# A change to a kernel

A Trainium2 kernel in Tile. Each change is traced through the code before it is run; then its result is given, and at the end why.

## The inputs

From the reference program:

~~~python
kernel_name = 'mk_xattn_ffn_d4_seqx_r4_b090d6'
~~~

The reference program's inputs, by name, type and shape:

~~~text
x: float32 [2, 1024, 256]
ctx_1024: float32 [2, 77, 256]
fside_Bx16xSxS2_0: float32 [2, 16, 1024, 77]
mask_Bx1xS2_ik0: int32 [2, 1, 77]
mask_Bx1xSxS2_bf0: bool [2, 1, 1024, 77]
L0_xattn_Wq: float32 [1024, 256]
L0_xattn_bq: float32 [1024]
L0_xattn_Wk: float32 [1024, 256]
L0_xattn_bk: float32 [1024]
L0_xattn_Wv: float32 [1024, 256]
L0_xattn_bv: float32 [1024]
L0_xattn_Wo: float32 [256, 1024]
L0_xattn_bo: float32 [256]
L0_ffn_W_in: float32 [256, 1024]
L0_ffn_b_in: float32 [1024]
L0_ffn_W_out: float32 [1024, 256]
L0_ffn_b_out: float32 [256]
L1_xattn_Wq: float32 [256, 256]
L1_xattn_Wk: float32 [256, 256]
L1_xattn_Wv: float32 [256, 256]
L1_xattn_Wo: float32 [256, 256]
L1_xattn_W1: float32 [1024, 256]
L1_xattn_b1: float32 [1024]
L1_xattn_W2: float32 [256, 1024]
L1_xattn_b2: float32 [256]
L1_xattn_g1: float32 [256]
L1_xattn_be1: float32 [256]
L1_xattn_g2: float32 [256]
L1_xattn_be2: float32 [256]
L1_ffn_ln1_g: float32 [256]
L1_ffn_ln1_b: float32 [256]
L1_ffn_w_qkv: float32 [256, 768]
L1_ffn_b_qkv: float32 [768]
L1_ffn_w_o: float32 [256, 256]
L1_ffn_b_o: float32 [256]
L1_ffn_ln2_g: float32 [256]
L1_ffn_ln2_b: float32 [256]
L1_ffn_gate_w: float32 [256, 8]
L1_ffn_gate_b: float32 [8]
L1_ffn_W1: float32 [8, 256, 1024]
L1_ffn_b1: float32 [8, 1024]
L1_ffn_W2: float32 [8, 1024, 256]
L1_ffn_b2: float32 [8, 256]
L2_ffn_Wg: float32 [256, 8]
L2_ffn_bg: float32 [8]
L2_ffn_W1: float32 [8, 256, 1024]
L2_ffn_b1: float32 [8, 1024]
L2_ffn_W2: float32 [8, 1024, 256]
L2_ffn_b2: float32 [8, 256]
L3_xattn_wq: float32 [256, 256]
L3_xattn_bq: float32 [256]
L3_xattn_wk: float32 [256, 256]
L3_xattn_bk: float32 [256]
L3_xattn_wv: float32 [256, 256]
L3_xattn_bv: float32 [256]
L3_xattn_wo: float32 [256, 256]
L3_xattn_bo: float32 [256]
L3_ffn_Wr: float32 [256, 8]
L3_ffn_br: float32 [8]
L3_ffn_W1: float32 [8, 256, 1024]
L3_ffn_W2: float32 [8, 1024, 256]
~~~

## The kernel

This version passes the check below. Parts that the changes do not touch are left out, as marked.

~~~python
from contextlib import ExitStack
import concourse.bass as bass
import concourse.tile as tile
from concourse import bass_isa, mybir
from concourse.masks import make_identity
from concourse._compat import with_exitstack
F32 = mybir.dt.float32
F32R = mybir.dt.float32r
I32 = mybir.dt.int32
U8 = mybir.dt.uint8
AF = mybir.ActivationFunctionType
ALU = mybir.AluOpType
AX = mybir.AxisListType
PSUM = bass.MemoryType.PSUM
P = 128
B, S, D = 2, 1024, 256
SK = 77
T = B * S
NT = T // P
NB = 4
TB = T // NB
NC = D // P
FF = 1024
NF = FF // P
E = 8
EPS = 1e-5
MAGIC = 12582912.0
@with_exitstack
def tile_layers(ctx: ExitStack, tc: tile.TileContext, a, out: bass.AP):
    nc = tc.nc
    const = ctx.enter_context(tc.tile_pool(name="const", bufs=1))
    resid = ctx.enter_context(tc.tile_pool(name="resid", bufs=1))
    rowp = ctx.enter_context(tc.tile_pool(name="rows", bufs=3))
    wbig = ctx.enter_context(tc.tile_pool(name="wbig", bufs=4))
    small = ctx.enter_context(tc.tile_pool(name="small", bufs=2))
    x_sb = resid.tile([P, NT, D], F32, name="x_sb")
    z_sb = resid.tile([P, NT, D], F32, name="z_sb")
    zT = resid.tile([P, 2, NC, T], F32R, name="zT")
    def big(name):
        w = wbig.tile([P, 2 * FF], F32, tag="wbig", name="w_" + name)
        w = w.rearrange("p (c f) -> p c f", f=a[name].shape[-1])
        nc.sync.dma_start(w, a[name].rearrange("(c p) f -> p c f", p=P))
        return w
    def big_expert(name, e):
        w = wbig.tile([P, 2 * FF], F32, tag="wbig", name=f"w_{name}_{e}")
        w = w.rearrange("p (c f) -> p c f", f=a[name].shape[-1])
        nc.sync.dma_start(w, a[name][e].rearrange("(c p) f -> p c f", p=P))
        return w
    def mid(name, pool, **kw):
        k, n = a[name].shape
        w = pool.tile([P, k // P, n], F32, name="w_" + name, **kw)
        nc.sync.dma_start(w, a[name].rearrange("(c p) f -> p c f", p=P))
        return w
    def column(name):
        shape = list(a[name].shape)
        t = const.tile(shape, F32, name="c_" + name)
        nc.scalar.dma_start(t, a[name])
        return t
    def row(name, dtype=F32):
        n = a[name].shape[-1]
        t = rowp.tile([P, n], dtype, tag=f"row{n}", name="r_" + name)
        nc.scalar.dma_start(t, a[name].partition_broadcast(P))
        return t
# ... lines 64 to 67 left out
    ctxT = const.tile([P, NC, B * SK], F32, name="ctxT")
# ... lines 69 to 71 left out
    ident = const.tile([P, P], F32, name="ident")
    make_identity(nc, ident)
    rank = const.tile([P, E], F32, name="rank")
# ... lines 75 to 77 left out
    def f32(ap):
        return ap.bitcast(F32)
    def split(hi, lo, src):
        nc.scalar.copy(hi, src)
        nc.vector.tensor_sub(lo, src, f32(hi))
    def split_biased(hi, lo, src, bias):
        nc.scalar.activation(hi, src, AF.Identity, bias=bias)
        nc.vector.scalar_tensor_tensor(lo, src, bias, f32(hi), ALU.add, ALU.subtract)
    def split_tile(pool, src, name, **kw):
        w = pool.tile([P, 2] + list(src.shape[1:]), F32R, name=name, tag=name, **kw)
        split(w[:, 0], w[:, 1], src)
        return w
    def mm3(ps, pairs):
        steps = [m for (lh, ll), (rh, rl) in pairs for m in ((lh, rh), (lh, rl), (ll, rh))]
        for n, (l, r) in enumerate(steps):
            nc.tensor.matmul(ps, l, r, start=(n == 0), stop=(n == len(steps) - 1))
    def parts(w, *idx):
        return tuple(w[(slice(None), p) + idx] for p in range(2))
    def zparts(c, cols):
        return parts(zT, c, cols)
    def stats(src, tiles):
        n = len(tiles)
        mv = small.tile([P, n, 2], F32, tag="mv", name="mv", bufs=4)
        for j, t in enumerate(tiles):
            st = small.tile([P, 6], F32, tag="st", name="st", bufs=4)
            nc.vector.bn_stats(st, src[:, t, :])
            nc.vector.bn_aggr(mv[:, j, :], st)
        v = small.tile([P, n], F32, tag="var", name="var", bufs=4)
        nc.vector.tensor_scalar(v, mv[:, :, 1], EPS, None, ALU.add)
        y = small.tile([P, n], F32, tag="rstd", name="rstd", bufs=4)
        u = small.tile([P, n], F32, tag="rstd_u", name="rstd_u", bufs=4)
# ... lines 109 to 115 left out
        return mv, y
    def normalise(dst, src, t, j, st):
        mv, rstd = st
        nc.vector.tensor_scalar(
            dst, src[:, t, :], mv[:, j, 0:1], rstd[:, j : j + 1], ALU.subtract, ALU.mult
        )
    def flip(psum, src, i, evac):
        for c in range(NC):
            ps = psum.tile([P, TB], F32, tag="mm", name="ps_t")
            for j in range(4):
                nc.tensor.transpose(
                    ps[:, j * P : (j + 1) * P], src[:, j, c * P : (c + 1) * P], ident
                )
            evac(zparts(c, slice(i * TB, (i + 1) * TB)), ps, c)
    def layernorm_T(src, keep=None, g=None, b=None):
        with tc.tile_pool(name="ps_ln", bufs=3, space=PSUM) as psum, tc.tile_pool(
            name="ln", bufs=2
        ) as tmp:
            for i in range(NB):
                st = stats(src, range(4 * i, 4 * i + 4))
                if keep is None:
                    zb = tmp.tile([P, 4, D], F32, tag="zb", name="zb")
                else:
                    zb = keep[:, 4 * i : 4 * i + 4, :]
                for j in range(4):
                    normalise(zb[:, j, :], src, 4 * i + j, j, st)
                def plain(dst, ps, c):
                    split(*dst, ps)
                def affine(dst, ps, c):
                    t = tmp.tile([P, TB], F32, tag="aff", name="aff")
                    nc.vector.tensor_scalar(
                        t, ps, g[:, c : c + 1], b[:, c : c + 1], ALU.mult, ALU.add
                    )
                    split(*dst, t)
                flip(psum, zb, i, plain if g is None else affine)
    def add_row(dst, r):
        for t in range(NT):
            nc.gpsimd.tensor_add(dst[:, t, :], dst[:, t, :], r)
    bout0 = row("L0_b_out")
    with tc.tile_pool(name="l0", bufs=1) as l0, tc.tile_pool(
        name="l0ps", bufs=2, space=PSUM
    ) as ps0, tc.tile_pool(name="l0pk", bufs=1, space=PSUM) as psk:
        kT = l0.tile([P, NF, B * SK], F32, name="kT0")
        vT = l0.tile([P, NF, B * SK], F32, name="vT0")
        for dst, w, bias in ((kT, WkT, bk0), (vT, WvT, bv0)):
            for f in range(NF):
                ps = psk.tile([P, 512], F32, tag="mm", name="ps_kv")
# ... lines 163 to 170 left out
                nc.vector.tensor_scalar(
                    dst[:, f, :], ps[:, : B * SK], bias[:, f : f + 1], None, ALU.add
                )
        G = l0.tile([P, 2, NC, B * SK], F32R, name="G0")
        for c in range(NC):
            ps = psk.tile([P, 512], F32, tag="mm", name="ps_g")
# ... lines 177 to 188 left out
        for b in range(B):
            keys = slice(b * SK, (b + 1) * SK)
            ps = psk.tile([P, 512], F32, tag="mm", name="ps_vo")
            for f in range(NF):
# ... lines 193 to 195 left out
            vo = l0.tile([P, D], F32, tag="vo", name="vo", bufs=2)
            nc.scalar.dma_start(vo[SK : SK + 1, :], a["L0_bo"])
            vraw = l0.tile([P, D], F32, tag="vraw", name="vraw", bufs=2)
            nc.scalar.copy(vraw[:SK], ps[:SK, :D])
            psb = psk.tile([P, 512], F32, tag="mm", name="ps_bq")
# ... lines 201 to 204 left out
            bqk = l0.tile([P, 1], F32, tag="bqk", name="bqk", bufs=2)
            nc.vector.tensor_copy(bqk[:SK], psb[:SK, :1])
            sc = ps0.tile([P, S], F32, tag="sc", name="sc0", bufs=1)
            for h in range(2):
                cols = slice(b * S + h * 512, b * S + (h + 1) * 512)
                mm3(
                    sc[:SK, h * 512 : (h + 1) * 512],
                    [(parts(G, c, keys), zparts(c, cols)) for c in range(NC)],
                )
            mx = l0.tile([P, 1], F32, tag="mx", name="mx0", bufs=2)
            nc.vector.tensor_reduce(mx[:SK], sc[:SK], AX.X, ALU.max)
            top = l0.tile([P, 1], F32, tag="top", name="top0", bufs=2)
            nc.vector.tensor_add(top[:SK], mx[:SK], bqk[:SK])
            nb = l0.tile([P, 1], F32, tag="nb", name="nb0", bufs=2)
            nc.vector.tensor_scalar(nb[:SK], bqk[:SK], top[:SK], scale, ALU.subtract, ALU.mult)
            pr = l0.tile([P, S], F32, tag="pr", name="pr0", bufs=2)
            nc.gpsimd.memset(pr[64:P], 1.0)
            sm = l0.tile([P, 1], F32, tag="sm", name="sm0", bufs=2)
            nc.scalar.activation(
                pr[:SK], sc[:SK], AF.Exp, bias=nb[:SK], scale=scale, accum_out=sm[:SK]
            )
            nc.vector.reciprocal(sm[:SK], sm[:SK])
            nc.vector.tensor_scalar(vo[:SK], vraw[:SK], sm[:SK], None, ALU.mult)
            for t in range(0, NT // B, 2):
                po = ps0.tile([P, 2, D], F32, tag="po", name="po0")
# ... lines 230 to 239 left out
    def scales(s, inv, amax, top):
        nc.vector.tensor_scalar(amax, amax, 1e-8, None, ALU.max)
        nc.vector.reciprocal(s, amax)
        nc.vector.tensor_scalar(s, s, top, None, ALU.mult)
        nc.vector.tensor_scalar(inv, amax, 1.0 / top, None, ALU.mult)
    def whole_amax(parts_):
        m = small.tile([P, 1], F32, tag="am1", name="am1")
        nc.vector.tensor_reduce(m, parts_, AX.X, ALU.max)
        r = small.tile([P, 1], F32, tag="am2", name="am2")
        nc.gpsimd.partition_all_reduce(r, m, P, bass_isa.ReduceOp.max)
        return r
    def round_to(dst, src, s):
        nc.vector.tensor_scalar(dst, src, s, MAGIC, ALU.mult, ALU.add)
        nc.vector.tensor_scalar(dst, dst, MAGIC, None, ALU.subtract)
    with tc.tile_pool(name="f0", bufs=1) as f0, tc.tile_pool(
        name="f0ps", bufs=6, space=PSUM
    ) as psf:
        wam = f0.tile([P, NF], F32, name="wam")
        nc.vector.tensor_reduce(wam, Win_fd, AX.X, ALU.max, apply_absolute_value=True)
        ws = f0.tile([P, NF], F32, name="ws")
        wi = f0.tile([P, NF], F32, name="wi")
# ... lines 261 to 263 left out
        Win = wbig.tile([P, NC, FF], F32R, tag="wbig", name="Win_q")
        for c in range(NC):
            for h in range(2):
                ps = psf.tile([P, 512], F32, tag="mm", name="ps_w")
# ... lines 268 to 274 left out
        oam = f0.tile([P, NF], F32, name="oam")
        nc.vector.tensor_reduce(oam, Wout, AX.X, ALU.max, apply_absolute_value=True)
        os_ = f0.tile([P, NF], F32, name="os")
        oi = f0.tile([P, NF], F32, name="oi")
        scales(os_, oi, oam, 127.0)
        Woq = wbig.tile([P, NF, D], F32R, tag="wbig", name="Wout_q")
# ... lines 281 to 284 left out
        zam = f0.tile([P, NT], F32, name="zam")
# ... lines 286 to 297 left out
        xs = f0.tile([P, 1], F32, name="xs")
        xi = f0.tile([P, 1], F32, name="xi")
        scales(xs, xi, am, 32767.0)
        def rounded(dst, ps, c):
            t = f0.tile([P, TB], F32, tag="zr", name="zr", bufs=3)
            round_to(t, ps, xs)
            split(*dst, t)
        for i in range(NB):
            flip(psf, z_sb[:, 4 * i : 4 * i + 4, :], i, rounded)
        hs = f0.tile([P, NF], F32, name="hs")
        nc.vector.tensor_scalar(hs, wi, xi, None, ALU.mult)
        add_row(x_sb, bout0)
        hT = f0.tile([P, NF, T], F32, name="hT0")
        ham = f0.tile([P, NF], F32, name="ham")
        for f in range(NF):
            for i in range(NB):
                ps = psf.tile([P, 512], F32, tag="mm", name="ps_h")
# ... lines 315 to 333 left out
        qs = f0.tile([P, 1], F32, name="qs")
        qi = f0.tile([P, 1], F32, name="qi")
        scales(qs, qi, am, 32767.0)
        for i in range(2 * NB):
# ... lines 338 to 340 left out
            hq = f0.tile([P, 2, NF, 256], F32R, tag="hq", name="hq", bufs=1)
# ... lines 342 to 346 left out
            for j in range(2):
                po = psf.tile([P, 512], F32, tag="mm", name="ps_o")
# ... lines 349 to 360 left out
    def context_attention(res, wq, wk, wv, wo, bq, bk, bv, score, scale=1.0):
        with tc.tile_pool(name="ca", bufs=1) as ca, tc.tile_pool(
            name="cw", bufs=3
        ) as cw, tc.tile_pool(name="ca_s", bufs=2, space=PSUM) as ps_s, tc.tile_pool(
            name="ca_t", bufs=1, space=PSUM
        ) as ps_t, tc.tile_pool(name="ca_m", bufs=2, space=PSUM) as ps_m:
            head_mask = ca.tile([P, 8], F32, name="head_mask")
            nc.sync.dma_start(head_mask, a["head_mask"])
            key_mask = ca.tile([P, 3, 4], F32, name="key_mask")
# ... lines 370 to 372 left out
            kD = ca.tile([P, 2, 2, B, 8, SK], F32R, name="kD")
            for s in range(2):
                ps = ps_m.tile([P, 512], F32, tag="mm", name="ps_k")
# ... lines 376 to 383 left out
                ks = ca.tile([P, 2, B * SK], F32R, tag="ks", name="ks", bufs=2)
# ... lines 385 to 397 left out
            vD = ca.tile([P, B, 3, 4, 4, 17], F32, name="vD")
            ctxR = ca.tile([P, NC, B, 4, SK], F32, name="ctxR")
            for j in range(4):
                nc.gpsimd.tensor_copy(
                    ctxR[:, :, :, j, :], ctxT.rearrange("p c (b k) -> p c b k", b=B)
                )
            for b in range(B):
                for ch in range(3):
                    n = min(P, 4 * SK - ch * P)
                    ps = ps_m.tile([P, 512], F32, tag="mm", name="ps_v")
# ... lines 408 to 415 left out
                    vb = ca.tile([P, D], F32, tag="vb", name="vb", bufs=2)
                    if bv is None:
                        nc.scalar.copy(vb[:n], ps[:n, :D])
                    else:
                        nc.vector.tensor_add(vb[:n], ps[:n, :D], bv[:n])
                    mask = key_mask[:n, ch]
# ... lines 422 to 428 left out
            for i in range(NB):
                b = i // (NB // B)
                qT = cw.tile([P, 2, 2, TB], F32R, tag="qT", name="qTc", bufs=2)
                for s in range(2):
                    ps = ps_m.tile([P, 512], F32, tag="mm", name="ps_q")
                    mm3(
                        ps,
                        [
                            (parts(wqs, c, slice(s * P, (s + 1) * P)), zparts(c, slice(i * TB, (i + 1) * TB)))
                            for c in range(NC)
                        ],
                    )
                    if bq is None:
                        split(qT[:, 0, s], qT[:, 1, s], ps)
                    else:
                        split_biased(qT[:, 0, s], qT[:, 1, s], ps, bq[:, s : s + 1])
                for jt in range(4):
                    t = 4 * i + jt
                    toks = slice(jt * P, (jt + 1) * P)
                    side = score(cw, t, None, None, None)
                    po = ps_m.tile([P, 4, 4, 17], F32, tag="mm", name="ps_av")
                    for s in range(2):
                        sp = ps_s.tile([P, 2, 512], F32, tag="s", name="ps_s")
# ... lines 452 to 457 left out
                        sc = cw.tile([P, 8, SK], F32, tag="sc", name="sc", bufs=5)
                        score(cw, t, s, (sp, sc), side)
                        mx = cw.tile([P, 8, 1], F32, tag="mx", name="mx", bufs=6)
                        nc.vector.tensor_reduce(mx[:, :, 0], sc, AX.X, ALU.max)
                        nc.gpsimd.tensor_sub(sc, sc, mx.to_broadcast([P, 8, SK]))
                        nc.scalar.activation(sc, sc, AF.Exp, scale=scale)
                        tp = ps_t.tile([P, 6, P], F32, tag="t", name="ps_pt")
                        pT = cw.tile([P, 6, P], F32, tag="pT", name="pT", bufs=3)
                        for g in range(2):
                            flat = sc[:, 4 * g : 4 * g + 4, :].rearrange("p j k -> p (j k)")
                            for ch in range(3):
                                n = min(P, 4 * SK - ch * P)
                                nc.tensor.transpose(
                                    tp[:n, 3 * g + ch, :], flat[:, ch * P : ch * P + n], ident
                                )
                        for g in range(2):
                            copy = nc.vector.tensor_copy if g else nc.scalar.copy
                            copy(pT[:, 3 * g : 3 * g + 2, :], tp[:, 3 * g : 3 * g + 2, :])
                        n = 4 * SK - 2 * P
# ... lines 477 to 487 left out
                    rs = cw.tile([P, 4, 4, 1], F32, tag="rs", name="rs")
                    nc.vector.reciprocal(rs, po[:, :, :, 16:17])
                    o = cw.tile([P, 4, 4, 16], F32, tag="o", name="oc")
                    nc.vector.tensor_mul(o, po[:, :, :, 0:16], rs.to_broadcast([P, 4, 4, 16]))
                    project_out(cw, ps_m, o.rearrange("p g j d -> p (g j d)"), wo_, res, t)
    def project_out(pool, psum, o, wo, res, t):
        tp = psum.tile([P, 512], F32, tag="mm", name="ps_ot")
        for c in range(NC):
            nc.tensor.transpose(tp[:, c * P : (c + 1) * P], o[:, c * P : (c + 1) * P], ident)
        oT = pool.tile([P, D], F32, tag="oT", name="oT", bufs=2)
        nc.scalar.copy(oT, tp[:, :D])
        ps = psum.tile([P, 512], F32, tag="mm", name="ps_wo")
        for c in range(NC):
            nc.tensor.matmul(
                ps[:, :D], oT[:, c * P : (c + 1) * P], wo[:, c, :], start=(c == 0), stop=(c == NC - 1)
            )
        nc.vector.tensor_add(res[:, t, :], ps[:, :D], res[:, t, :])
    FB = 256
    class Hidden:
        def __init__(self, pool, psum, act):
            self.pool, self.psum, self.act, self.last = pool, psum, act, None
        def block(self, i, w1, bias, w2, use):
            hT = self.pool.tile([P, 2, NF, FB], F32R, tag="hT", name="hT")
            for f in range(0, NF, 2):
                ps = self.psum.tile([P, 2, FB], F32, tag="h", name="ps_h")
                h = self.pool.tile([P, 2, FB], F32, tag="h", name="h32", bufs=2)
                for j in range(2):
                    mm3(
                        ps[:, j, :],
                        [
                            (parts(w1, c, slice((f + j) * P, (f + j + 1) * P)), zparts(c, slice(i * FB, (i + 1) * FB)))
                            for c in range(NC)
                        ],
                    )
                if bias is None:
                    nc.scalar.activation(h, ps, self.act)
                else:
                    for j in range(2):
                        nc.scalar.activation(h[:, j], ps[:, j], self.act, bias=bias[:, f + j : f + j + 1])
                nc.vector.tensor_copy(hT[:, 0, f : f + 2], h)
                nc.vector.tensor_sub(hT[:, 1, f : f + 2], h, f32(hT[:, 0, f : f + 2]))
            self.flush()
            self.last = (i, hT, w2, use)
        def flush(self):
            if self.last is None:
                return
            i, hT, w2, use = self.last
            self.last = None
            for j in range(2):
                po = self.psum.tile([P, 512], F32, tag="o", name="ps_o")
                mm3(
                    po[:, :D],
                    [(parts(hT, f, slice(j * P, (j + 1) * P)), parts(w2, f)) for f in range(NF)],
                )
                use(2 * i + j, po[:, :D])
    def experts(name, first, act, bias, ew, following=None, store=False):
        with tc.tile_pool(name="moe", bufs=2) as pool, tc.tile_pool(
            name="moeps", bufs=4, space=PSUM
        ) as psum:
            hid = Hidden(pool, psum, act)
            r1, r2 = first
            for e in range(E):
                w1, w2 = split_tile(pool, r1, "w1s"), split_tile(pool, r2, "w2s", bufs=1)
                if e + 1 < E:
                    r1, r2 = big_expert(name + "_W1", e + 1), big_expert(name + "_W2", e + 1)
                elif following is not None:
                    r1, r2 = big_expert(following + "_W1", 0), big_expert(following + "_W2", 0)
                def use(t, po, e=e):
                    nc.vector.scalar_tensor_tensor(
                        x_sb[:, t, :], po, ew[:, t, e : e + 1], x_sb[:, t, :], ALU.mult, ALU.add
                    )
                    if store and e == E - 1:
                        nc.sync.dma_start(out_dram[:, t, :], x_sb[:, t, :])
                for i in range(T // FB):
                    hid.block(i, w1, None if bias is None else bias[:, e, :], w2, use)
            hid.flush()
            return r1, r2
    def gate_logits(w, bias_row):
        lg = gtile("lg")
        with tc.tile_pool(name="gps", bufs=1, space=PSUM) as psum:
            ws = gates.tile([P, NC, 2, E], F32R, name="g_ws")
            split(ws[:, :, 0], ws[:, :, 1], w)
            ps = psum.tile([P, NT, 2, E], F32, name="ps_g")
# ... lines 571 to 582 left out
    def gtile(name, last=E):
        return gates.tile([P, NT, last], F32, tag=name, name="g_" + name)
    def wide(t):
        return t.to_broadcast([P, NT, E])
    def first_equal(values, to, name):
        sel, rk = gtile(name), gtile("rk", 1)
        nc.vector.tensor_tensor(sel, values, wide(to), ALU.is_equal)
        nc.vector.tensor_mul(sel, sel, rank.unsqueeze(1).to_broadcast([P, NT, E]))
        nc.vector.tensor_reduce(rk[:, :, 0], sel, AX.X, ALU.max)
        nc.vector.tensor_tensor(sel, sel, wide(rk), ALU.is_equal)
        return sel
    def row_max(values, name):
        mx = gtile(name, 1)
        nc.vector.tensor_reduce(mx[:, :, 0], values, AX.X, ALU.max)
        return mx
    def expert_bias(ew, b2):
        with tc.tile_pool(name="eb", bufs=1) as pool, tc.tile_pool(
            name="ebps", bufs=3, space=PSUM
        ) as psum:
            ewT = pool.tile([E, T], F32, name="ewT")
            for i in range(NB):
                ps = psum.tile([P, TB], F32, tag="mm", name="ps_ew")
# ... lines 605 to 607 left out
            for t in range(0, NT, 2):
                ps = psum.tile([P, 2, D], F32, tag="mm", name="ps_eb")
# ... lines 610 to 617 left out
    b1x = column("L1x_b1")
    layernorm_T(x_sb, keep=z_sb)
    add_row(x_sb, be2)
    def score_bias(pool, t, s, tiles, side):
        if s is None:
            fb = pool.tile([P, 16, SK], F32, tag="fb", name="fb", bufs=2)
            nc.gpsimd.dma_start(fb, a["fside"][t * P : (t + 1) * P])
            return fb
        sp, sc = tiles
# ... lines 627 to 636 left out
    context_attention(
        z_sb, "L1x_WqT", "L1x_WkT", "L1x_WvT", "L1x_WoT", None, None, None, score_bias
    )
    layernorm_T(z_sb, g=g1, b=be1)
    add_row(z_sb, b2x)
    with tc.tile_pool(name="f1", bufs=2) as pool, tc.tile_pool(
        name="f1ps", bufs=4, space=PSUM
    ) as psum:
        w1, w2 = split_tile(pool, W1x, "w1s"), split_tile(pool, W2x, "w2s")
        first = big_expert("L1f_W1", 0), big_expert("L1f_W2", 0)
        hid = Hidden(pool, psum, AF.Gelu)
        for i in range(T // FB):
            hid.block(
                i, w1, b1x, w2, lambda t, po: nc.vector.tensor_add(z_sb[:, t, :], po, z_sb[:, t, :])
            )
        hid.flush()
    for i in range(NB):
        st = stats(z_sb, range(4 * i, 4 * i + 4))
        for j in range(4):
            t = 4 * i + j
            normalise(z_sb[:, t, :], z_sb, t, j, st)
            nc.gpsimd.tensor_mul(z_sb[:, t, :], z_sb[:, t, :], g2)
            nc.vector.tensor_add(x_sb[:, t, :], x_sb[:, t, :], z_sb[:, t, :])
    ga, ba, gb, bb = (column(f"L1f_{n}") for n in ("ln1_g", "ln1_b", "ln2_g", "ln2_b"))
    bq1, bk1, b11 = column("L1f_bq"), column("L1f_bk"), column("L1f_b1")
# ... lines 662 to 664 left out
    for i in range(NB):
        st = stats(x_sb, range(4 * i, 4 * i + 4))
        for j in range(4):
            normalise(z_sb[:, 4 * i + j, :], x_sb, 4 * i + j, j, st)
    layernorm_T(z_sb, g=ga, b=ba)
    add_row(z_sb, bo1)
    with tc.tile_pool(name="sa", bufs=1) as sa, tc.tile_pool(
        name="sa_p", bufs=3
    ) as sp_, tc.tile_pool(name="sa_s", bufs=3, space=PSUM) as ps_s, tc.tile_pool(
        name="sa_o", bufs=1, space=PSUM
    ) as ps_o, tc.tile_pool(name="sa_m", bufs=1, space=PSUM) as ps_m:
        sel = sa.tile([P, 4, P], F32R, name="sel")
        sel_raw = wbig.tile([P, 4, P], F32, tag="wbig", name="sel_raw")
        nc.sync.dma_start(sel_raw, a["sel"])
        nc.scalar.copy(sel, sel_raw)
        ones_at = sa.tile([P, 2], F32, name="ones_at")
        nc.sync.dma_start(ones_at, a["ones_at"])
        wq1, wk1, wv1 = (
            split_tile(sa, mid(f"L1f_{n}", sp_, tag="pT", bufs=2), n + "s") for n in ("wq", "wk", "wv")
        )
        wo1 = mid("L1f_wo", sa)
        nm = sa.tile([P, 8, P], F32R, name="nm")
        nc.gpsimd.memset(f32(nm), 0.0)
        def rows_of(g):
            return slice(64 * g, 64 * g + 64)
        def values(b):
            vf = sa.tile([P, 8, 16 * 17 + 15], F32, tag="v", name="vs", bufs=2)
            nc.gpsimd.memset(vf, 1.0)
            v = vf[:, :, : 16 * 17].rearrange("p t (h d) -> p t h d", d=17)
            for t in range(8):
                ps = ps_m.tile([P, 512], F32, tag="mm", name="ps_v1")
                toks = slice(b * S + t * P, b * S + (t + 1) * P)
                mm3(ps[:, :D], [(zparts(c, toks), parts(wv1, c)) for c in range(NC)])
                nc.vector.tensor_add(
                    v[:, t, :, 0:16],
                    ps[:, :D].rearrange("p (h d) -> p h d", d=16),
                    bv1.rearrange("p (h d) -> p h d", d=16),
                )
            return vf
        def project_heads(b, s):
            qk = []
            for w, bias in ((wq1, bq1), (wk1, bk1)):
                d = wbig.tile([P, 2, S], F32R, tag="wbig", name="qk")
                for h in range(2):
                    ps = ps_m.tile([P, 512], F32, tag="mm", name="ps_qk")
                    cols = slice(b * S + h * 512, b * S + (h + 1) * 512)
                    mm3(
                        ps,
                        [(parts(w, c, slice(s * P, (s + 1) * P)), zparts(c, cols)) for c in range(NC)],
                    )
                    dh = slice(h * 512, (h + 1) * 512)
                    split_biased(d[:, 0, dh], d[:, 1, dh], ps, bias[:, s : s + 1])
                qk.append(d)
            return qk
        class Four:
            def __init__(self, b, s, qk, vf, o):
                self.s, self.vf, self.o, self.Q, self.K = s, vf, o, [], []
                for u in range(2):
                    rows = slice(64 * (s % 2) + 32 * u, 64 * (s % 2) + 32 * u + 32)
                    for w, src in enumerate(qk):
                        ps = ps_s.tile([P, 2, 512], F32, tag="s", name="ps_sel")
                        for h in range(2):
                            for p in range(2):
                                nc.tensor.matmul(
                                    ps[:, h, :],
                                    sel[rows, 2 * w + p, :],
                                    src[rows, p, h * 512 : (h + 1) * 512],
                                    start=(p == 0),
                                    stop=(p == 1),
                                )
                        d = sp_.tile([P, S], F32R, tag="qk"[w] + str(u), name="stack", bufs=2)
                        flat = ps.rearrange("p h n -> p (h n)")
                        if w == 0:
                            nc.scalar.copy(d, flat)
                        else:
                            nc.scalar.activation(d, flat, AF.Identity, bias=ones_at[:, u : u + 1])
                        (self.K if w else self.Q).append(d)
                self.m = sp_.tile([P, 8, 2, 2], F32, tag="m", name="m1")
            def maxima(self, t, u):
                pss = [ps_s.tile([P, 2, 512], F32, tag="s", name="ps_s1") for _ in range(2)]
                for h in range(2):
                    for g in range(2):
                        nc.tensor.matmul(
                            pss[g][:, h, :],
                            self.Q[u][rows_of(g), t * P : (t + 1) * P],
                            self.K[u][rows_of(g), h * 512 : (h + 1) * 512],
                            start=True,
                            stop=True,
                        )
                for g in range(2):
                    nc.vector.tensor_reduce(
                        self.m[:, t, g, u : u + 1], pss[g], AX.XY, ALU.max, negate=True
                    )
            def put_maxima(self):
                at = nm.rearrange("p t (g r) -> p t g r", g=2)[:, :, :, 48:52].rearrange(
                    "p t g (u two) -> p t g u two", two=2
                )
                nc.vector.tensor_copy(at[..., 0], self.m)
                nc.vector.tensor_sub(at[..., 1], self.m, f32(at[..., 0]))
                ps = ps_s.tile([P, 8, P], F32, tag="s", name="ps_nm")
                for t in range(8):
                    nc.tensor.transpose(ps[:, t, :], f32(nm[:, t, :]), ident)
                for u in range(2):
                    nc.vector.tensor_add(self.Q[u], ps.rearrange("p t n -> p (t n)"), f32(self.Q[u]))
            def weights(self, h, k):
                s = self.s
                if k == 0:
                    self.po = ps_o.tile([P, 512], F32, tag="o", name="ps_av1")
                po = self.po
                pT = sp_.tile([P, 4, 512], F32, tag="pT", name="pT1", bufs=2)
                for u in range(2):
                    ps = ps_s.tile([P, 2, 512], F32, tag="s", name="ps_s2")
                    for g in range(2):
                        nc.tensor.matmul(
                            ps[:, g, :],
                            self.K[u][rows_of(g), k * P : (k + 1) * P],
                            self.Q[u][rows_of(g), h * 512 : (h + 1) * 512],
                            start=True,
                            stop=True,
                        )
                    nc.scalar.activation(pT[:, 2 * u : 2 * u + 2, :], ps, AF.Exp, scale=0.25)
                for g in range(4):
                    at = 17 * (4 * s + g)
                    nc.tensor.matmul(
                        po[32 * g : 32 * g + 32, :],
                        self.vf[:, k, at : at + 32],
                        pT[:, g, :],
                        start=(k == 0),
                        stop=(k == 7),
                    )
                if k < 7:
                    return
                oT = sp_.tile([P, 512], F32, tag="oT1", name="oT1", bufs=1)
                nc.scalar.copy(oT, po)
                tp = ps_m.tile([P, 4, 4, 32], F32, tag="mm", name="ps_on")
                for j in range(4):
                    nc.tensor.transpose(
                        tp[:, j].rearrange("p g d -> p (g d)"), oT[:, j * P : (j + 1) * P], ident
                    )
                rs = sp_.tile([P, 4, 4, 1], F32, tag="rs", name="rs1")
                nc.vector.reciprocal(rs, tp[:, :, :, 16:17])
                nc.vector.tensor_mul(
                    self.o[:, 4 * h : 4 * h + 4, s * 64 : (s + 1) * 64].rearrange(
                        "p j (g d) -> p j g d", d=16
                    ),
                    tp[:, :, :, 0:16],
                    rs.to_broadcast([P, 4, 4, 16]),
                )
        now = None
        for n in range(4 * B + 1):
            nxt = None
            if n < 4 * B:
                b, s = n // 4, n % 4
                if s == 0:
                    vf = values(b)
                    o = sa.tile([P, 8, D], F32, tag="o", name="os1", bufs=1)
                if s % 2 == 0:
                    qk = project_heads(b, s // 2)
                nxt = Four(b, s, qk, vf, o)
            for i in range(16):
                if now is not None:
                    now.weights(i // 8, i % 8)
                if nxt is not None and i < 12:
                    for j in range(4 * i // 3, 4 * (i + 1) // 3):
                        nxt.maxima(j // 2, j % 2)
                    if i == 11:
                        nxt.put_maxima()
            if now is not None and n % 4 == 0:
                for t in range(8):
                    project_out(sp_, ps_m, now.o[:, t, :], wo1, z_sb, 2 * n - 8 + t)
            now = nxt
    layernorm_T(z_sb, g=gb, b=bb)
    for t in range(NT):
        nc.gpsimd.tensor_add(x_sb[:, t, :], x_sb[:, t, :], z_sb[:, t, :])
    with tc.tile_pool(name="gates", bufs=1) as gates:
        lg = gate_logits(gw1, gb1)
# ... lines 841 to 856 left out
        expert_bias(ew, b21)
        first = experts("L1f", first, AF.Relu, b11, ew, following="L2f")
    mask_i = row("mask_ik", I32)
    negk = const.tile([P, B * SK], F32, name="negk")
# ... lines 861 to 863 left out
    with tc.tile_pool(name="l2", bufs=3) as pool, tc.tile_pool(
        name="l2ps", bufs=2, space=PSUM
    ) as psum:
        ctx_sb = pool.tile([SK, B, D], F32, bufs=1, name="ctx_sb")
        nc.sync.dma_start(ctx_sb, a["ctx"].rearrange("b k d -> k b d"))
        ctxS = pool.tile([P, 2, NC, B * SK], F32R, bufs=1, name="ctxS")
        split(ctxS[:, 0], ctxS[:, 1], ctxT)
        for i in range(NB):
            b = i // (NB // B)
            keys = slice(b * SK, (b + 1) * SK)
            ps = psum.tile([P, 4, SK + 1], F32, tag="s", name="ps_s")
            at = 0 if b == 0 else b * SK - 1
            for j in range(4):
                t = 4 * i + j
                mm3(
                    ps[:, j, :],
                    [
                        (zparts(c, slice(t * P, (t + 1) * P)), parts(ctxS, c, slice(at, at + SK + 1)))
                        for c in range(NC)
                    ],
                )
            sc = pool.tile([P, 4, SK], F32, tag="sc", name="sc2")
            nc.vector.scalar_tensor_tensor(
                sc,
                ps[:, :, b * SK - at : (b + 1) * SK - at],
                1.0 / 16.0,
                negk[:, keys].unsqueeze(1).to_broadcast([P, 4, SK]), ALU.mult, ALU.add
            )
            mx = pool.tile([P, 4, 1], F32, tag="mx", name="mx2")
# ... lines 893 to 895 left out
            rs = pool.tile([P, 4], F32, tag="rs", name="rs2")
            nc.vector.tensor_reduce(rs, sc, AX.X, ALU.add)
            nc.vector.reciprocal(rs, rs)
            tp = psum.tile([P, 4, P], F32, tag="t", name="ps_t2")
            for j in range(4):
                nc.tensor.transpose(tp[:SK, j, :], sc[:, j, :], ident)
            pT = pool.tile([SK, 4, P], F32, tag="pT", name="pT2")
            nc.scalar.copy(pT, tp[:SK])
            for j in range(4):
                t = 4 * i + j
                po = psum.tile([P, 512], F32, tag="o", name="ps_o2")
# ... lines 907 to 913 left out
    with tc.tile_pool(name="gates", bufs=1) as gates:
# ... lines 915 to 919 left out
        expert_bias(ew, b22)
        first = experts("L2f", first, AF.Relu, b12, ew, following="L3f")
    bq3, bk3 = column("L3x_bq"), column("L3x_bk")
    bv3, bo3 = row("L3x_bv"), row("L3x_bo")
    layernorm_T(x_sb)
    add_row(x_sb, bo3)
    neg_c = const.tile([P, 1], F32, name="neg_c")
    nc.vector.memset(neg_c, -4e9)
    def score_masked(pool, t, s, tiles, side):
        if s is None:
            mb = pool.tile([P, SK], U8, tag="mb", name="mb")
            nc.gpsimd.dma_start(mb, a["mask_bf"][t * P : (t + 1) * P])
            return mb
        sp, sc = tiles
        nc.scalar.copy(sc.rearrange("p (g h) k -> p g (h k)", g=2), sp[:, :, : 4 * SK])
        nc.vector.copy_predicated(
            sc,
            side.unsqueeze(1).to_broadcast([P, 8, SK]),
            neg_c.unsqueeze(1).to_broadcast([P, 8, SK]),
        )
# ... lines 940 to 944 left out
    with tc.tile_pool(name="gates", bufs=1) as gates:
# ... lines 946 to 954 left out
        nc.vector.tensor_mul(ew, s1, wide(m1))
        experts("L3f", first, AF.Gelu, None, ew, store=True)
def _constants():
    import numpy as np
    sel = np.zeros((4, 2, 16, 4, 2, 64), np.float32)
    for w, places in enumerate(((0, 32), (16,), (0, 16), (32,))):
        for at in places:
            for g in range(2):
                for d in range(16):
                    sel[:, g, d, w, g, at + d] = 1
    ones_at = np.zeros((2, 64, 2), np.float32)
    for u in range(2):
        ones_at[:, 48 + 2 * u : 50 + 2 * u, u] = 1
    head_mask = np.zeros((P, 8), np.float32)
    head_mask[np.arange(P), np.arange(P) // 16] = 1
    key_mask = np.zeros((3 * P, 4), np.float32)
    key_mask[np.arange(4 * SK), np.arange(4 * SK) // SK] = 1
    return {
        "sel": sel.reshape(P, 4, P),
        "ones_at": ones_at.reshape(P, 2),
        "head_mask": head_mask,
        "key_mask": key_mask.reshape(3, P, 4).transpose(1, 0, 2),
    }
def _layout(i):
    import numpy as np
    i = {k: np.asarray(v) for k, v in i.items()}
    def part(v):
        return v.reshape(-1, P).T
    def line(v):
        return v.reshape(1, -1)
    def chunks(w):
        return w.reshape(2, P, -1).transpose(1, 0, 2)
    def per_expert(v):
        return v.reshape(E, NF, P).transpose(2, 0, 1)
    qkv, bqkv = i["L1_ffn_w_qkv"], i["L1_ffn_b_qkv"]
    r = {
        "x": i["x"].reshape(T, D),
        "ctx": i["ctx_1024"],
        "ctxT": i["ctx_1024"].reshape(B * SK, D).T,
        "fside": i["fside_Bx16xSxS2_0"].transpose(0, 2, 1, 3).reshape(T, 16, SK),
        "mask_ik": line(i["mask_Bx1xS2_ik0"]),
        "mask_bf": i["mask_Bx1xSxS2_bf0"].reshape(T, SK),
        "L0_Wq": i["L0_xattn_Wq"],
        "L0_WkT": i["L0_xattn_Wk"].T,
# ... lines 999 to 1033 left out
        "L1f_gate_b": line(i["L1_ffn_gate_b"]),
        "L1f_W1": i["L1_ffn_W1"],
        "L1f_b1": per_expert(i["L1_ffn_b1"]),
        "L1f_W2": i["L1_ffn_W2"],
        "L1f_b2": i["L1_ffn_b2"],
        "L2f_Wg": chunks(i["L2_ffn_Wg"]),
# ... lines 1040 to 1057 left out
    r.update(_constants())
    return {k: np.ascontiguousarray(v) for k, v in r.items()}
def kernel(**inputs):
    import concourse.bacc as bacc
# ... lines 1062 to 1064 left out
    for name, v in _layout(inputs).items():
        arrays[f"in_{name}"] = v
        args[name] = nc.dram_tensor(
            f"in_{name}", v.shape, mybir.dt.from_np(v.dtype), kind="ExternalInput"
        ).ap()
    out = nc.dram_tensor("out_x", (T, D), F32, kind="ExternalOutput").ap()
    with tile.TileContext(nc) as tc:
        tile_layers(tc, args, out)
    r = run(nc, [arrays], core_ids=[0])
    return r.results[0]["out_x"].reshape(B, S, D)
~~~

## The check

Each version is built for the chip and then run in the instruction-level simulator with its race detector on. The run must end, and the outputs must be finite and agree with the reference within bounds. A version can fail by a data race, a semaphore race, a deadlock, NaN or inf, wrong values, a read of memory that it has not written, or a refusal by the build. The simulator fills memory that was never written with NaN and refuses most reads of bytes that still belong to an earlier tile. Tile gives a tile its slot at its first write; tiles of one tag take their slots in the order in which the code first writes them, while other ready work may be reordered; a deadlock over slots is found when the kernel is built.

## Change 1, to the kernel above

~~~diff
--- before.py
+++ after.py
@@ -31,7 +31,7 @@
     const = ctx.enter_context(tc.tile_pool(name="const", bufs=1))
     resid = ctx.enter_context(tc.tile_pool(name="resid", bufs=1))
     rowp = ctx.enter_context(tc.tile_pool(name="rows", bufs=3))
-    wbig = ctx.enter_context(tc.tile_pool(name="wbig", bufs=4))
+    wbig = ctx.enter_context(tc.tile_pool(name="wbig", bufs=3))
     small = ctx.enter_context(tc.tile_pool(name="small", bufs=2))
     x_sb = resid.tile([P, NT, D], F32, name="x_sb")
     z_sb = resid.tile([P, NT, D], F32, name="z_sb")
@@ -673,11 +673,11 @@
     ) as sp_, tc.tile_pool(name="sa_s", bufs=3, space=PSUM) as ps_s, tc.tile_pool(
         name="sa_o", bufs=1, space=PSUM
     ) as ps_o, tc.tile_pool(name="sa_m", bufs=1, space=PSUM) as ps_m:
-        sel = sa.tile([P, 4, P], F32R, name="sel")
-        sel_raw = wbig.tile([P, 4, P], F32, tag="wbig", name="sel_raw")
+        sel = sa.tile([P, 6, P], F32R, name="sel")
+        sel_raw = wbig.tile([P, 6, P], F32, tag="wbig", name="sel_raw")
         nc.sync.dma_start(sel_raw, a["sel"])
         nc.scalar.copy(sel, sel_raw)
-        ones_at = sa.tile([P, 2], F32, name="ones_at")
+        ones_at = sa.tile([P, 4], F32, name="ones_at")
         nc.sync.dma_start(ones_at, a["ones_at"])
         wq1, wk1, wv1 = (
             split_tile(sa, mid(f"L1f_{n}", sp_, tag="pT", bufs=2), n + "s") for n in ("wq", "wk", "wv")
@@ -685,10 +685,8 @@
         wo1 = mid("L1f_wo", sa)
         nm = sa.tile([P, 8, P], F32R, name="nm")
         nc.gpsimd.memset(f32(nm), 0.0)
-        def rows_of(g):
-            return slice(64 * g, 64 * g + 64)
         def values(b):
-            vf = sa.tile([P, 8, 16 * 17 + 15], F32, tag="v", name="vs", bufs=2)
+            vf = sa.tile([P, 8, 16 * 17 + 15], F32, tag="v", name="vs", bufs=1)
             nc.gpsimd.memset(vf, 1.0)
             v = vf[:, :, : 16 * 17].rearrange("p t (h d) -> p t h d", d=17)
             for t in range(8):
@@ -721,7 +719,8 @@
                 self.s, self.vf, self.o, self.Q, self.K = s, vf, o, [], []
                 for u in range(2):
                     rows = slice(64 * (s % 2) + 32 * u, 64 * (s % 2) + 32 * u + 32)
-                    for w, src in enumerate(qk):
+                    ks = []
+                    for w, src in ((0, qk[0]), (1, qk[1]), (2, qk[1])):
                         ps = ps_s.tile([P, 2, 512], F32, tag="s", name="ps_sel")
                         for h in range(2):
                             for p in range(2):
@@ -732,13 +731,16 @@
                                     start=(p == 0),
                                     stop=(p == 1),
                                 )
-                        d = sp_.tile([P, S], F32R, tag="qk"[w] + str(u), name="stack", bufs=2)
+                        d = sp_.tile([P, S], F32R, tag="qkk"[w] + f"{w}{u}", name="stack", bufs=2)
                         flat = ps.rearrange("p h n -> p (h n)")
                         if w == 0:
                             nc.scalar.copy(d, flat)
+                            self.Q.append(d)
                         else:
-                            nc.scalar.activation(d, flat, AF.Identity, bias=ones_at[:, u : u + 1])
-                        (self.K if w else self.Q).append(d)
+                            at = 2 * u + w - 1
+                            nc.scalar.activation(d, flat, AF.Identity, bias=ones_at[:, at : at + 1])
+                            ks.append(d)
+                    self.K.append(ks)
                 self.m = sp_.tile([P, 8, 2, 2], F32, tag="m", name="m1")
             def maxima(self, t, u):
                 pss = [ps_s.tile([P, 2, 512], F32, tag="s", name="ps_s1") for _ in range(2)]
@@ -746,8 +748,8 @@
                     for g in range(2):
                         nc.tensor.matmul(
                             pss[g][:, h, :],
-                            self.Q[u][rows_of(g), t * P : (t + 1) * P],
-                            self.K[u][rows_of(g), h * 512 : (h + 1) * 512],
+                            self.Q[u][:, t * P : (t + 1) * P],
+                            self.K[u][g][:, h * 512 : (h + 1) * 512],
                             start=True,
                             stop=True,
                         )
@@ -777,8 +779,8 @@
                     for g in range(2):
                         nc.tensor.matmul(
                             ps[:, g, :],
-                            self.K[u][rows_of(g), k * P : (k + 1) * P],
-                            self.Q[u][rows_of(g), h * 512 : (h + 1) * 512],
+                            self.K[u][g][:, k * P : (k + 1) * P],
+                            self.Q[u][:, h * 512 : (h + 1) * 512],
                             start=True,
                             stop=True,
                         )
@@ -956,22 +958,23 @@
         experts("L3f", first, AF.Gelu, None, ew, store=True)
 def _constants():
     import numpy as np
-    sel = np.zeros((4, 2, 16, 4, 2, 64), np.float32)
-    for w, places in enumerate(((0, 32), (16,), (0, 16), (32,))):
+    sel = np.zeros((4, 2, 16, 6, 2, 64), np.float32)
+    for w, places in enumerate(((0, 32), (16,), (0, 16), (32,), (0, 16), (32,))):
         for at in places:
-            for g in range(2):
+            for g in {0, 1} if w < 2 else {w // 2 - 1}:
                 for d in range(16):
                     sel[:, g, d, w, g, at + d] = 1
-    ones_at = np.zeros((2, 64, 2), np.float32)
+    ones_at = np.zeros((2, 64, 2, 2), np.float32)
     for u in range(2):
-        ones_at[:, 48 + 2 * u : 50 + 2 * u, u] = 1
+        for g in range(2):
+            ones_at[g, 48 + 2 * u : 50 + 2 * u, u, g] = 1
     head_mask = np.zeros((P, 8), np.float32)
     head_mask[np.arange(P), np.arange(P) // 16] = 1
     key_mask = np.zeros((3 * P, 4), np.float32)
     key_mask[np.arange(4 * SK), np.arange(4 * SK) // SK] = 1
     return {
-        "sel": sel.reshape(P, 4, P),
-        "ones_at": ones_at.reshape(P, 2),
+        "sel": sel.reshape(P, 6, P),
+        "ones_at": ones_at.reshape(P, 4),
         "head_mask": head_mask,
         "key_mask": key_mask.reshape(3, P, 4).transpose(1, 0, 2),
     }
~~~

### Trace

1. The diff, hunk by hunk.
 - `wbig` pool: `bufs=4` becomes 3, so tag "wbig" has three 8 KiB slots.
 - `sel`, `sel_raw` go from 4 to 6 planes; `ones_at` goes from 2 to 4 columns.
 - `rows_of` is removed; `vs` (tag "v") goes from `bufs=2` to 1.
 - `Four.__init__`: three sources per `u`; stack tags become q0u, k1u, k2u, two buffers each; `self.K[u]` becomes a list of two.
 - `maxima`, `weights`: 128-row contraction, K chosen by `g`.
 - `_constants`: `sel` and `ones_at` get the new shapes.

2. Constants. For `w < 2` both `g` are set, as before. Planes 2 and 3 are set for `g = 0` only, planes 4 and 5 for `g = 1` only, by `{w // 2 - 1}`. `sel[rows, 2 * w + p, :]` uses planes 0,1 for Q, 2,3 for K with g=0, and 4,5 for K with g=1. `ones_at[g, 48 + 2 * u : 50 + 2 * u, u, g]` reshaped to `(P, 4)` puts (u, g) in column `2 * u + g`. The code reads `at = 2 * u + w - 1`, which for w=1,2 is g=0,1. These agree.

3. Arithmetic of the scores. Is Q with all 128 rows against K of one `g` still one head's score? The K stack of g=0 has rows 64 to 127 zero: `sel` has no entry there, and the bias is 0 there. Q's rows of the other half are finite, and their product with zero is zero. `put_maxima` still writes columns 48:52 in both halves, so the maximum of head `g` is multiplied only by the ones in K's half `g`. The values are right. The operands are F32R at partition 0, 128 rows by at most 128 stationary columns and 512 moving columns, and each output is one 2 KiB bank, within the limit the Trainium skill gives in its PSUM page.

4. Space in the attention phase. Stacks: 4 tags × 2 × 4096 = 32768 B become 6 × 2 × 4096 = 49152 B, so +16384. `sel`: +1024. `wbig`: −8192. `vs`: 8 × 287 × 4 = 9184, so −9184. The net is +32 B plus at most one padding step for `ones_at`. `sel_raw` needs 6 × 128 × 4 = 3072 B of its 8192 B slot. Growth is negligible; the full total cannot be formed because `const` is partly left out.

5. Stack buffers. `now` and `nxt` are both live, so two generations of each stack tag are live, which two buffers hold. The third generation is built only after `now.weights` of the oldest has been written in code. This place holds.

6. Slots of "wbig" in the attention. Who holds the three? In the f1 block, `first = big_expert("L1f_W1", 0), big_expert("L1f_W2", 0)` is loaded by DMA before attention. The printed reader of both is `split_tile(pool, r1, "w1s"), split_tile(pool, r2, "w2s", bufs=1)` inside `experts("L1f", first, ...)`, after the `sa` block. So two of three slots are held across it. `sel_raw` takes the third and gives it back after `nc.scalar.copy(sel, sel_raw)`.

7. Then `project_heads(0, 0)`: the first `d` (q) takes that third slot. The second `d` (k) needs a slot at its first write, `split_biased(d[:, 0, dh], ...)`. Can q go first? Its last readers are the selection matmuls of `Four(0, 0)` and `Four(0, 1)`. Within `Four(0, 0)` the order in tag "s" is (u=0,w=0) reading q, (u=0,w=1) reading k, (u=0,w=2) reading k, (u=1,w=0) reading q. Tiles of tag "s" are first written in code order, so the second read group of q cannot start before the group that reads k. So q waits for k, and k waits for q's slot.

8. Could the expert weights be split early and release their slots? Their copies go to the "moe" pool: w1s 2 × 16 KiB, w2s 16 KiB, hT 2 × 16 KiB, h 2 × 2 KiB, 84 KiB in all. The attention pools hold about: stacks 48, pT 16, vs 9, o 8, wq/wk/wv splits 12, nm 4, sel 3, wo1 2, oT1 2, oT 2, some 106 KiB. With x_sb 16, z_sb 16, zT 32 and wbig 24 this exceeds the roughly 208 KiB the Trainium skill gives as usable in its SBUF page. The "moe" pool therefore must reuse attention space and cannot be written until attention is over. The cycle of step 7 has no way out. With four slots, the fourth held k; that is exactly the slot removed.

9. `vs` with one buffer. At n=4, `values(1)` runs before the loop that calls `now.weights` for n=3, which still reads the old tile by `self.vf[:, k, at : at + 32]`. Does the new `nc.gpsimd.memset(vf, 1.0)` only wait, or can it block? It waits for the last `weights` of n=3. Those matmuls need `ps_s2` in tag "s", first written after the `ps_sel` tiles of `Four(1, 0)`. Those need `qk` from `project_heads(1, 0)`, whose `ps_qk` is in tag "mm" with `bufs=1`, after the `ps_v1` tiles. A `ps_v1` is released by `nc.vector.tensor_add(v[:, t, :, 0:16], ...)`, which needs the new `vf`. This closes a second cycle: vf(1), weights of n=3, `ps_sel` of n=4, `ps_qk`, `ps_v1`, vf(1).

10. The tile `os1`, also with one buffer, is not in such a cycle: its first write is in `weights` of n=4, after `project_out` of the old one at the end of trip n=4.

11. Layer 0 also puts `Win_q` and `Wout_q` in "wbig"; the loads beside them are partly left out, so nothing is concluded there.

12. Weighing. Constants, score arithmetic and stack buffers hold, and space is nearly level. Two slot cycles hold under every schedule that keeps the order within a tag: q and k share one free "wbig" slot from the first `Four`, and the single `vs` buffer blocks at n=4. Both are waits for slots, which the build finds before any value is computed. The forecast is a deadlock found at the build, the "wbig" cycle met first.

Verdict before the run: it deadlocks (chance of passing: 3 in 100).

### Result

The version deadlocked.

~~~text
DeadlockException: Deadlock detected!
Tile vs_6516 (needed by I-6517, InstMemset from kernel.py::690) is waiting for a slot of tag 'v' of pool 'sa' (bufs=1); all of that tag's slots are held by vs_4947.
Tile ps_qk_5043 (needed by I-5044, InstMatmult from kernel.py::93) is waiting for a slot of tag 'mm' of pool 'sa_m' (bufs=1); all of that tag's slots are held by ps_qk_5034.
Tile qk_5033 (needed by I-5041, InstActivation from kernel.py::84) is waiting for a slot of tag 'wbig' of pool 'wbig' (bufs=3); all of that tag's slots are held by qk_5014, w_L1f_W1_0_3373, w_L1f_W2_0_3375.
If the tiles on a line above must be live at the same time, raise bufs= for their tag or give some of them another tag.
  line 1074, in kernel: with tile.TileContext(nc) as tc:
~~~

## Trying a fix

Steps 6, 7 and 9 found both cycles: `qk_5033` against `qk_5014`, `w_L1f_W1_0_3373` and `w_L1f_W2_0_3375`; `vs_6516` against `vs_4947`. The repair keeps the reduced buffers, loading expert weights after attention and calling `values` after the old `vs` tile's last `weights`.

~~~diff
--- before.py
+++ after.py
@@ -644,5 +644,4 @@
     ) as psum:
         w1, w2 = split_tile(pool, W1x, "w1s"), split_tile(pool, W2x, "w2s")
-        first = big_expert("L1f_W1", 0), big_expert("L1f_W2", 0)
         hid = Hidden(pool, psum, AF.Gelu)
         for i in range(T // FB):
@@ -819,5 +818,5 @@
                 b, s = n // 4, n % 4
                 if s == 0:
-                    vf = values(b)
+                    vf = None
                     o = sa.tile([P, 8, D], F32, tag="o", name="os1", bufs=1)
                 if s % 2 == 0:
@@ -832,8 +831,11 @@
                     if i == 11:
                         nxt.put_maxima()
+            if nxt is not None and n % 4 == 0:
+                vf = nxt.vf = values(b)
             if now is not None and n % 4 == 0:
                 for t in range(8):
                     project_out(sp_, ps_m, now.o[:, t, :], wo1, z_sb, 2 * n - 8 + t)
             now = nxt
+    first = big_expert("L1f_W1", 0), big_expert("L1f_W2", 0)
     layernorm_T(z_sb, g=gb, b=bb)
     for t in range(NT):
~~~

All three "wbig" slots now serve q and k, and the next q finds one free. The second `vs` is written after every reader of the first in code, before its own `weights` in trip 5. Space is unchanged. The risk is a left-out later user of "wbig" that needs a fourth slot; it looks smaller than the chance that the cycles are gone. Chance of passing: 85 in 100.

The patched version passed the check.

The run confirms the two moves together; neither was run alone, so the separate need for the later `values` call is argued from code, not proven. It ran in the simulator, not on a chip. The patch cures the fault and keeps the 128-row contraction and the reduced buffers. In the code it gives up loading the first L1f expert weights ahead of the attention, and projecting `values` ahead of the first `maxima` of each batch. The printed lines show no further place to mend.

## Why change 1 failed

The deciding rule is the check's: a tile gets its slot at its first write, and tiles of one tag are first written in code order. A wait for a slot is therefore a cycle when no holder can give its slot back before the waiting tile is written, because each holder's last reader waits for that tile through data, through the order within a tag, or through space that is not yet free. Before the change, `bufs=4` gave K the fourth "wbig" slot beside the prefetched weights, and `bufs=2` gave the second batch's values their own tile.

On a chip. The build stops while the instructions are being ordered, so no program exists and nothing reaches a chip.

The trace in hindsight. Steps 6, 7 and 8 decided it, and they hold. Recounted: step 4 nets 16384 + 1024 − 8192 − 9184 = 32 B; step 8 gives 84 KiB for "moe" and 106 KiB for attention, and with 88 KiB of resident and "wbig" tiles 278 KiB, above 208.

Step 9's second cycle follows from the code. The message's line on tag "v" alone does not prove it, since the first cycle also leaves the old values tile held; that fault by itself was not run. The patched version has neither cycle.

Step 11's doubt about `Win_q` and `Wout_q`, left open because of left-out lines, is settled by the message: the three slots of tag "wbig" there hold the L1f weights and Q, so the layer-0 tiles of that tag had all been given slots and had given them back under `bufs=3`.

To carry over. When a change lowers `bufs` of a tag, list every tile of that tag still live at each later first write, prefetched weights with late readers included. Coming later in the code is not enough by itself, since other ready work may be reordered.
